# A change to a kernel

A Trainium2 kernel in raw Bass. Each change is traced through the code before it is run; then its result is given, and at the end why.

## The inputs

The reference program's inputs, by name, type and shape:

~~~text
x: float32 [2500, 512]
src: int32 [40000]
dst: int32 [40000]
edge_type_10: int32 [40000]
edge_weight: float32 [40000]
L0_gnn_Wq: float32 [2, 512, 512]
L0_gnn_bq: float32 [2, 512]
L0_gnn_Wk: float32 [2, 512, 512]
L0_gnn_bk: float32 [2, 512]
L0_gnn_Wv: float32 [2, 512, 512]
L0_gnn_bv: float32 [2, 512]
L0_gnn_Ws: float32 [2, 512, 512]
L0_gnn_bs: float32 [2, 512]
L0_gnn_W1: float32 [512, 1024]
L0_gnn_b1: float32 [1024]
L0_gnn_W2: float32 [1024, 512]
L0_gnn_b2: float32 [512]
L0_gnn_ln_g: float32 [512]
L0_gnn_ln_b: float32 [512]
~~~

## The kernel

This version passes the check below. Parts that the changes do not touch are left out, as marked.

~~~python
import concourse.bass as bass
from concourse import mybir
from contextlib import ExitStack
F32 = mybir.dt.float32
F32R = mybir.dt.float32r
U8 = mybir.dt.uint8
BF16 = mybir.dt.bfloat16
I32 = mybir.dt.int32
ALU = mybir.AluOpType
ACT = mybir.ActivationFunctionType
AX = mybir.AxisListType
P = 128
NODES, EDGES, C, HEADS, LAYERS = 2500, 40000, 512, 8, 2
HID = 2 * C
D = C // HEADS
KC = C // P
# ... lines 17 to 19 left out
TPS = 2
# ... lines 21 to 27 left out
STEPS = SCORE_STEPS
TILES = STEPS * TPS
CHUNKS = P // HEADS
CT = -(-FINE // CHUNKS)
SCORED = CT * CHUNKS
SLOTS = CT * P
HALF = 8
TAIL = SCORE_STEPS % HALF
BODY = 2 * HALF
USES = BODY + 1
HALVES = -(-STEPS // HALF)
LISTED = HALVES * HALF
MIXED = -(-STEPS // BODY)
LONE = BLOCKS + BLOCKS % 2
RING, V_RING = HALF, BODY
# ... lines 43 to 49 stand in the diff
XS = 4
LOCALS = 4
BIASES = 4
KEY_BIAS = slice(96, 98)
NONE = 255
# ... lines 55 to 57 left out
BIG = 1e30
PAD_DST = 1 << 20
EPS = 1e-5
assert TILES == FINE and LISTED * TPS <= SCORED and LONE // TPS <= STEPS // BODY
assert SCORED <= FINE_TABLE and SCORED == -(-SCORE_STEPS // HALF) * HALF * TPS
Q_BY = 5
assert all(-(-i * FINE_ROWS // BLOCKS) // TPS >= HALF * (i - 1) + Q_BY for i in range(1, BLOCKS))
class Shared:
    pass
class Phase:
    def __init__(self, nc, stack, tag):
        self.nc, self.stack, self.tag, self.sems = nc, stack, tag, []
    def sb(self, name, shape, dt=F32):
        return self.stack.enter_context(self.nc.sbuf_tensor(f"{self.tag}_{name}", shape, dt))
    def ps(self, name, shape):
        return self.stack.enter_context(self.nc.psum_tensor(f"{self.tag}_{name}", shape, F32))
    def sem(self, name):
        self.sems.append(self.nc.alloc_semaphore(f"{self.tag}_{name}"))
# ... lines 76 to 81 left out
    def link(ins):
        count[0] += 1
        ins.then_inc(sem, 1)
        eng.wait_ge(sem, count[0])
    return link
def eight_values(nc, engine, row, n, largest):
    return nc.values_load_multi_w_load_instructions(
        row[0:1, bass.ds(n, HALF)], engines=[engine], min_val=0, max_val=largest,
        skip_runtime_bounds_check_because="made on the chip as the number of a block, below BLOCKS for every step")[1]
def build_constants(nc, k):
    with ExitStack() as stack:
        ph = Phase(nc, stack, "const")
# ... lines 94 to 96 left out
        with nc.Block() as block:
            @block.gpsimd
            def _(pool):
                nc.gpsimd.iota(row_i[:], pattern=[[1, P]], base=0, channel_multiplier=0).then_inc(iotas_done, 1)
                nc.gpsimd.iota(col_i[:], pattern=[[0, 1]], base=0, channel_multiplier=1).then_inc(iotas_done, 1)
            @block.vector
            def _(dve):
# ... lines 104 to 107 left out
                nc.vector.tensor_copy(k.iota_row[:], row_i[:])
                link(nc.vector.tensor_copy(k.iota_col[:], col_i[:]))
                link(nc.vector.tensor_scalar(k.ident[:], k.iota_row[:], k.iota_col[:, 0:1], None, ALU.is_equal))
# ... lines 111 to 118 left out
def first_keys(nc, k):
    with ExitStack() as stack:
        ph = Phase(nc, stack, "keys0")
        KS = 4
        w_k = [ph.sb(f"w_k_{part}", [P, KC, C], F32R) for part in ("hi", "lo")]
# ... lines 124 to 129 left out
        flat_xt = lambda b, part: xt[:, b % XS, part].rearrange("p c n -> p (c n)")
# ... lines 131 to 140 left out
        first, size, begins, ends_at = (ph.sb(n, [P, BLOCKS]) for n in ("first", "size", "begins", "ends_at"))
# ... lines 142 to 145 left out
        before, sizes_before = ph.sb("before", [P, BLOCKS, BLOCKS]), ph.sb("sizes_before", [P, 2, BLOCKS, BLOCKS])
# ... lines 147 to 159 left out
        spare = 3 * SLOTS + 2
# ... lines 161 to 171 left out
        fresh, of_first, of_last = (marks[:, i * (SLOTS + 2):i * (SLOTS + 2) + n] for i, n in enumerate((SLOTS + 1, SLOTS, SLOTS)))
# ... lines 173 to 178 left out
        xt_ps = [ph.ps(f"xt_ps{i}", [P, C]) for i in range(2)]
        out_ps = [ph.ps(f"out_ps{i}", [P, C]) for i in range(2)]
# ... lines 181 to 191 left out
        dst_in, steps, counted, summed = (ph.sem(n) for n in ("dst_in", "steps", "counted", "summed"))
# ... lines 193 to 214 left out
        with nc.Block() as block:
            @block.sync
            def _(sp):
# ... lines 218 to 225 left out
                for b in range(BLOCKS):
# ... lines 227 to 247 left out
                    if b == BLOCKS - 2:
                        sp.wait_ge(fresh_known, 1)
                        sp.dma_start(k.fresh_d, fresh).then_inc(k.marks_out, 16)
# ... lines 251 to 261 left out
            def _(pool):
                pool.wait_ge(w_hi, 1)
                nc.gpsimd.tensor_tensor(k.wq[1][:], raw[:, 1], k.wq[0][:].bitcast(F32), ALU.subtract).then_inc(w_lo, 1)
                nc.gpsimd.memset(k.edge[:], 0.0).then_inc(edge_cleared, 1)
# ... lines 266 to 287 left out
            def _(pe):
                def turn(b):
# ... lines 290 to 346 left out
                for b in range(1, BLOCKS):
# ... lines 348 to 353 left out
                    if b == 1:
                        pe.wait_ge(counted, 1)
                        nc.tensor.matmul(small[:, 0:BLOCKS + 1], k.ones[:], count[:], start=True, stop=True).then_inc(summed, 1)
# ... lines 357 to 365 left out
            def _(act):
                def load_x(b):
                    act.dma_start(x[:, b % XS, :], k.x[b * P:(b + 1) * P, :]).then_inc(x_in[b % XS], 16)
                def high_part(b):
# ... lines 370 to 373 left out
                    nc.scalar.activation(flat_xt(b, 0), xt_ps[b % 2][:], ACT.Copy).then_inc(hi_ready, 1)
# ... lines 375 to 387 left out
                def spread_keys():
                    act.wait_ge(tables_taken, 1)
                    nc.scalar.copy(key8, by_chunk.unsqueeze(3).to_broadcast([P, CT, CHUNKS, HEADS])).then_inc(keys_ready, 1)
# ... lines 391 to 426 left out
            def _(dve):
# ... lines 428 to 430 left out
                def low_part(b):
                    dve.wait_ge(hi_ready, b + 1)
                    v.tensor_tensor(flat_xt(b, 1), xt_ps[b % 2][:], flat_xt(b, 0).bitcast(F32), ALU.subtract).then_inc(lo_ready, 1)
                def take_keys(b):
# ... lines 435 to 440 left out
                    v.tensor_tensor(k_out[:, u, :], out_ps[b % 2][:], bias_k[:], ALU.add).then_inc(out_done, 1)
# ... lines 442 to 453 left out
                def sizes():
                    dve.wait_ge(summed, 1)
# ... lines 456 to 572 left out
                def tile_numbers():
# ... lines 574 to 576 left out
                    dve.sem_inc(keys_known, 1)
# ... lines 578 to 603 left out
                def scale_starts():
                    v.tensor_scalar(fresh, starts, -BIG, None, ALU.mult).then_inc(fresh_known, 1)
# ... lines 606 to 689 left out
def gather_rows(nc, k, pool, table, rows, sources, index, held, first_index, wait_index, asked, arrived, rows_used, used, steps, begun=0):
# ... lines 691 to 696 left out
    def gather_half(half, turn, times, n_steps=HALF):
        wait_index(half, turn, times)
        for s in range(n_steps):
            pool.wait_ge(rows_used, used(half, turn, times, s))
            pool.sem_inc(asked, 1)
            slot = (HALF * turn + s) % ring
            for t in range(TPS):
                at = bass.IndirectOffsetOnAxis(ap=index[:, turn, s * TPS + t:s * TPS + t + 1], axis=0)
                nc.gpsimd.indirect_dma_start(rows[:, slot, t, :], None, table, at).then_inc(arrived[slot], 16)
    for turn in range(begun, turns if begun else 0):
        gather_half(turn, turn, 0)
    with pool.Fori(1 if begun else 0, halves // turns) as it:
        for turn in range(turns):
            gather_half(turns * it + turn, turn, it)
    for turn in range(halves % turns):
# ... lines 712 to 714 left out
def score(nc, k, layer):
    with ExitStack() as stack:
        ph = Phase(nc, stack, f"score{layer}")
# ... lines 718 to 725 left out
        if later:
            with ExitStack() as early:
                early.enter_context(nc.sbuf_tensor("score_pad", [P, BLOCKS * 2 * C - 2 * KC * C], F32))
                w_raw = early.enter_context(nc.sbuf_tensor("score_w_raw", [P, 2, KC, C], F32))
        q = ph.sb("q", [P, BLOCKS * 2 * C], F32R)
        hot = ph.sb("hot", [P, 2, PAIR], F32R)
# ... lines 732 to 755 left out
        with nc.Block() as block:
            @block.gpsimd
            def _(pool):
                gather_rows(nc, k, pool, k.k_d, rows, k.src_t[:], index, 1, first_index,
                            lambda half, turn, times: pool.wait_ge(index_ready, half + 1), asked, k.k_in, multiplied, lambda half, turn, times, s: HALF * half + s + 1, SCORE_STEPS)
# ... lines 761 to 768 left out
            def _(sp):
                def load_local(pair, slot):
                    sp.dma_start(local[:, slot, :], k.local_d[bass.ds(sp.snap(pair * PAIR), PAIR)].partition_broadcast(P)
                                 ).then_inc(local_in[slot], 16)
# ... lines 773 to 779 left out
                def store_skip(half, place):
                    node = first_node(place)
                    sp.wait_ge(skip_done, half + 1)
                    sp.dma_start(k.skip_d[layer][bass.ds(node, P), :], skip[:]).then_inc(skip_stored, 16)
# ... lines 784 to 805 left out
                def load_matrix(i):
                    sp.dma_start(w_raw[:, i], matrices[i][layer].rearrange("(c p) n -> p c n", p=P)).then_inc(w_raw_in[i], 16)
# ... lines 808 to 838 left out
            def _(pe):
                pe.sem_inc(q_ready, RING)
# ... lines 841 to 857 left out
                def body(it, sides):
                    for h in range(len(sides)):
# ... lines 860 to 862 left out
                        for s in range(HALF if len(sides) == 2 else TAIL):
# ... lines 864 to 866 left out
                            if s % HOT_STEPS == 0:
                                pe.wait_ge(hot_ready, PAIRS * half + s // HOT_STEPS + 1)
# ... lines 869 to 894 left out
            def _(dve):
                def multiply(step, s, times):
                    dve.wait_ge(k.k_in[s % RING], 16 * TPS * (gathered_before[s % RING] + times))
                    dve.wait_ge(q_ready, step)
                    dve.wait_ge(dve_summed, step)
                    nc.vector.tensor_tensor(prod[:, s % PRODS], q_ps[s % 2][:], rows[:, s % RING], ALU.mult
                                            ).then_inc(multiplied, 1)
                def add_up(n, step, s):
                    dve.wait_ge(multiplied, step)
                    nc.vector.tensor_reduce(
                        k.edge[:, bass.ds(n * TPS + 1, TPS), :],
                        prod[:, s % PRODS].rearrange("p t (h d) -> p t h d", d=D), AX.X, ALU.add
# ... lines 907 to 916 left out
                dve.sem_inc(index_ready, 1)
                dve.sem_inc(multiplied, RING)
                dve.sem_inc(dve_summed, PRODS + RING)
                dve.sem_inc(v_stored, 16)
                dve.sem_inc(v_done, 1)
                dve.sem_inc(skip_done, 1)
# ... lines 923 to 926 left out
                def body(it, sides, weights=False):
                    for h in range(len(sides)):
                        half = 2 * it + h
                        n = BODY * it + HALF * h
                        ends = len(sides) == 1
                        steps = TAIL if ends else HALF
                        step = None
                        for s in range(steps):
                            before, step = step, dve.snap(n + (s + RING + 1))
                            multiply(step, s, half + 1)
# ... lines 937 to 947 left out
                        add_up(n + steps - 1, step, steps - 1)
# ... lines 949 to 957 left out
            def _(act):
# ... lines 959 to 965 left out
                def one_hot(pair, part, slot, times):
                    act.wait_ge(local_in[part], 16 * times)
                    nc.scalar.activation(hot[:, slot, :], local[:, part, :], ACT.Square, bias=k.iota_col[:, 0:1], scale=-1.0
                                         ).then_inc(squared, 1)
                    act.wait_ge(squared, pair + 1)
                    nc.scalar.activation(hot[:, slot, :], hot[:, slot, :].bitcast(F32), ACT.Relu, bias=k.ones[:, 0:1], scale=-1.0
# ... lines 972 to 982 left out
                def body(it, sides, weights=False):
                    ends = len(sides) == 1
                    for s in range(TAIL if ends else BODY):
                        half = 2 * it + s // HALF
                        n = BODY * it + s
                        if s % HOT_STEPS == HOT_STEPS - 1 and not (ends and s >= TAIL - 2 * HOT_STEPS + 1):
                            ahead = s % HALF // HOT_STEPS + 2
# ... lines 990 to 1004 left out
def soften_collect(nc, k, layer):
    more = layer + 1 < LAYERS
    with ExitStack() as stack:
        ph = Phase(nc, stack, f"coll{layer}")
        ph.sb("rows_room", [P, V_RING, TPS, C])
        rows = k.v_ring
        seeds = [ph.sb(f"seeds{i}", [1, HEADS, CHUNKS]) for i in range(2)]
        carry = [ph.sb(f"carry{i}", [1, HEADS, CHUNKS]) for i in range(2)]
        carry_ch = [ph.sb(f"carry_ch{i}", [1, CHUNKS, HEADS]) for i in range(2)]
        carry_col = ph.sb("carry_col", [P, 2])
        TURNS = 2 * V_RING // HALF
# ... lines 1016 to 1032 stand in the diff
                raw = once.enter_context(nc.sbuf_tensor("coll_raw", [P, 2, KC // 2, C], F32))
                rows_raw = once.enter_context(nc.sbuf_tensor("coll_rows_raw", [BIASES, C], F32))
                rows_hi, rows_lo = (once.enter_context(nc.sbuf_tensor(f"coll_rows_{part}", [BIASES, C], F32R)) for part in ("hi", "lo"))
            xt = ph.sb("xt", [P, 2, 2, KC, P], F32R)
            x, skip = ph.sb("x", [P, C]), ph.sb("skip", [P, C])
            k_out = ph.sb("k_out", [P, 2, C])
            flat_xt = lambda u, part: xt[:, u, part].rearrange("p c n -> p (c n)")
            half_rows = lambda i: slice(i * KC // 2, (i + 1) * KC // 2)
            matrices, split_at = (k.Wk, k.Wq), (w_k, k.wq)
            bias_rows = (k.bq, k.bv, k.bs, k.bk)
# ... lines 1043 to 1058 stand in the diff
        carry_ready, carry_turned = ph.sem("carry_ready"), ph.sem("carry_turned")
        first_met, max_known, others_in = ph.sem("first_met"), ph.sem("max_known"), ph.sem("others_in")
        less_max, raised, back, steps = ph.sem("less_max"), ph.sem("raised"), ph.sem("back"), ph.sem("steps")
        e_known, cleared, fresh_in = ph.sem("e_known"), ph.sem("cleared"), ph.sem("fresh_in")
        gathered_before = [layer * -(-(STEPS - r) // V_RING) for r in range(V_RING)]
# ... lines 1064 to 1067 left out
        hot_ready, ev_dve, ev_act = ph.sem("hot_ready"), ph.sem("ev_dve"), ph.sem("ev_act")
        summed, added = ph.sem("summed"), ph.sem("added")
        e_taken, e_placed = ph.sem("e_taken"), ph.sem("e_placed")
        if more:
# ... lines 1072 to 1077 left out
        LOOPS = STEPS // BODY
        LAST_STEPS = STEPS % BODY
        READY = 2
        assert HALVES == 2 * LOOPS + 1 == BLOCKS - 1 + READY and LAST_STEPS < HALF and LAST_STEPS % HOT_STEPS == 0
        def steps_by(j, lone):
            pure = (j + 1) * (TILES - lone) // (BLOCKS * TPS)
            return pure + next(n for n in range(lone // TPS + 1) if n == lone // TPS or BODY * n - n >= pure)
        assert all(steps_by(j, lone) <= HALF * (j + READY) for j in range(BLOCKS - 1) for lone in range(0, LONE + 1, TPS))
        assert all(BODY * (j // 2) < HALF * (j + READY) for j in range(BLOCKS))
        scores = k.edge[:, 1:SCORED + 1, :].rearrange("p (c g) h -> p g c h", g=CT)
# ... lines 1088 to 1097 left out
        with nc.Block() as block:
            @block.gpsimd
            def _(pool):
                gather_rows(nc, k, pool, k.v_d, rows, k.step_src[:], index, TURNS - 1, first_index,
                            lambda half, turn, times: pool.wait_ge(index_in[turn], 16 * (times + 1)), asked, k.v_in, ev_dve,
                            lambda half, turn, times, s: 2 * USES * times + uses_before(turn) + s + 2 - turn % 2, STEPS, 1)
            @block.sync
            def _(sp):
                n = HALF * TPS
                sp.wait_ge(k.marks_out, 16 * 3)
                sp.dma_start(fresh[:, 0:SLOTS + 1], k.fresh_d).then_inc(fresh_in, 16)
                for i in range(2):
                    sp.dma_start(others[i][:], k.others_d[i]).then_inc(others_in, 16)
                def load(half, turn):
                    sp.dma_start(index[:, turn, :], k.step_src[:, bass.ds(half * n, n)]).then_inc(index_in[turn], 16)
                def load_when_free(half, turn, times=None):
                    count = USES + uses_before(turn - (TURNS - 1))
                    sp.wait_ge(ev_dve, count if times is None else 2 * USES * times + count)
                    load(half, turn % TURNS)
                def load_raw(m, i):
                    w = matrices[m][layer + 1].rearrange("(c p) n -> p c n", p=P)
# ... lines 1119 to 1121 left out
                def load_skip(j):
                    node = first_node(j)
                    wait_from(sp, x_ready, j)
                    sp.dma_start(skip[:], k.skip_d[layer][bass.ds(node, P), :]).then_inc(skip_in, 16)
# ... lines 1126 to 1134 left out
                def blocks_in(half, turn, times=None):
                    if times is not None:
                        load_when_free(half + (TURNS - 1), turn + TURNS - 1, times)
                    elif half + TURNS - 1 < HALVES:
                        load_when_free(half + TURNS - 1, half + TURNS - 1)
                    store_xt(half - (READY + 1), (turn + READY + 1) % 2)
                    if times is not None or half >= READY + 2:
                        store_k(half - (READY + 2), (turn + READY) % 2)
                    load_skip(half - (READY - 1))
                for turn in range(TURNS - 1):
                    sp.sem_inc(index_in[turn], 16)
                sp.wait_ge(first_index, 1)
                load(TURNS - 1, TURNS - 1)
                if not more:
                    with sp.Fori(1, HALVES // TURNS) as it:
                        for turn in range(TURNS):
                            load_when_free(TURNS * it + turn, turn, it)
                    for half in range(HALVES // TURNS * TURNS, HALVES):
                        load_when_free(half, half)
                else:
# ... lines 1155 to 1157 left out
                    for i, b in enumerate(bias_rows):
                        sp.dma_start(rows_raw[i:i + 1, :], b[layer + 1:layer + 2, :]).then_inc(rows_in, 16)
# ... lines 1160 to 1163 left out
                    for i in range(BIASES):
                        for part, at in ((rows_hi, 32 * i), (rows_lo, 32 * i + 1)):
                            sp.dma_start(k.bias[at:at + 1, :].bitcast(F32), part[i:i + 1, :].bitcast(F32)).then_inc(rows_put, 16)
# ... lines 1167 to 1172 left out
                    with sp.Fori(1, 4) as it:
                        for turn in range(4):
                            blocks_in(4 * it + turn, turn, it)
# ... lines 1176 to 1186 left out
            def _(pe):
                for n, piece in enumerate(PIECES):
                    pe.wait_ge(sorted_out, n + 1)
                    for g in piece:
                        last = nc.tensor.matmul(big[:, g * P:(g + 1) * P], fwd[:, g * P:(g + 1) * P], k.ident[:], is_transpose=True,
# ... lines 1192 to 1194 left out
                nc.tensor.matmul(small[0:1, 0:P], fwd[:, SLOTS - 1:SLOTS], k.ident[:], start=True, stop=True)
                nc.tensor.matmul(small[0:1, P:2 * P], bwd[:, 0:1], k.ident[:], start=True, stop=True).then_inc(ends_turned, 1)
# ... lines 1197 to 1202 left out
                for n in range(QUARTS + 1):
                    if n < QUARTS:
                        at = slice(n * QUART * P, min((n + 1) * QUART, CT) * P)
                        pe.wait_ge(max_known, n + 1)
                        nc.tensor.matmul(big[:, at], minus_ident[:], bwd[:, at], start=False, stop=True, skip_group_check=True).then_inc(less_max, 1)
                    if n > 0:
# ... lines 1209 to 1212 left out
                        for i in range(g, min(g + QUART, CT)):
                            last = nc.tensor.transpose(back_bank(n - 1)[:, (i - g) * P:(i - g + 1) * P], bwd[:, i * P:(i + 1) * P], k.ident[:])
                        last.then_inc(back, 1)
                def turn(j):
                    pe.wait_ge(x_ready, j + 1)
                    pe.wait_ge(lo_ready, j + 1)
                    for c in range(KC):
                        last = nc.tensor.transpose(xt_ps[:, c * P:(c + 1) * P], x[:, c * P:(c + 1) * P], k.ident[:])
                    last.then_inc(x_turned, 1)
                def key_product(j, u, items):
                    for i in items:
# ... lines 1224 to 1227 left out
                        last = side_product(nc, out_ps[u], xt[:, u], w_k, k.bias[KEY_BIAS, :], k.ones[KEY_BIAS, :].bitcast(F32R), c, m)
                        if i == SIDE - 1:
                            last.then_inc(product, 1)
                def body(it, turns, products, n_steps=BODY):
                    for s in range(n_steps):
                        h = s // HALF
                        if s % HOT_STEPS == 0:
                            pe.wait_ge(hot_ready, BODY // HOT_STEPS * it + s // HOT_STEPS + 1)
                        step = pe.snap(USES * it + (s + 2 + USES))
                        pe.wait_ge(ev_dve, step)
                        pe.wait_ge(ev_act, step)
                        for t in range(TPS):
                            u = t if s == 0 else s + 1
                            if s == 0 or t == 0:
                                if s > 0 and uses_since(u) == n_sums:
                                    pe.wait_ge(added, step)
                                else:
                                    pe.wait_ge(added, USES * it + (u + 1 + USES + n_sums - uses_since(u)))
                            m = hot[:, s // HOT_STEPS % HOTS, (s % HOT_STEPS) * TPS + t, :]
                            for part in range(2):
                                last = nc.tensor.matmul(sums[sum_slots[u]][:, part, :], m,
                                                        ev[:, s % EVS, t, part * AGG // 2:(part + 1) * AGG // 2],
                                                        start=s == 0 or t == 0, stop=s == 0 or t == TPS - 1)
                            if s == 0 or t == TPS - 1:
                                last.then_inc(summed, 1)
                        if products[h]:
                            each = 2 if n_steps == BODY else -(-SIDE // n_steps)
                            key_product(2 * it + h - (READY + 1), (h + READY + 1) % 2,
                                        range(each * (s % HALF), min(each * (s % HALF) + each, SIDE)))
                        if turns[h] and s % HALF == 5:
                            turn(2 * it + h - READY)
                if not more:
                    with pe.Fori(0, LOOPS) as it:
                        body(it, (False, False), (False, False))
                    body(LOOPS, (False,), (False,), LAST_STEPS)
                else:
# ... lines 1264 to 1266 left out
                    with pe.Fori(3, LOOPS) as it:
                        body(it, (True, True), (True, True))
                    body(LOOPS, (True,), (True,), LAST_STEPS)
                    key_product(BLOCKS - 2, 0, range(SIDE))
                    turn(BLOCKS - 1)
                    key_product(BLOCKS - 1, 1, range(SIDE))
            @block.vector
            def _(dve):
                dve.sem_inc(ev_dve, USES)
                link = chain(dve, steps)
                v = nc.vector
                scan = lambda out, flags, data, first: v.tensor_tensor_scan(out, flags, data, first, ALU.add, ALU.max)
                before, after = fresh[:, 0:SLOTS], fresh[:, 1:SLOTS + 1]
                by_tile = fwd[:].rearrange("p (g c h) -> p g c h", g=CT, h=HEADS)
# ... lines 1281 to 1284 left out
                first = -BIG
                for n, piece in enumerate(PIECES):
                    at = slice(piece[0] * P, (piece[-1] + 1) * P)
                    dve.wait_ge(turned, n + 1)
                    link(scan(fwd[:, at], before[:, at], big[:, at], first))
                    first = fwd[:, at.stop - 1:at.stop]
                scan(flip(bwd), flip(after), flip(fwd), -BIG).then_inc(ends_ready, 1)
# ... lines 1292 to 1298 left out
                last_f = small[0:1, 0:P].rearrange("p (c h) -> p h c", h=HEADS)
                first_b = small[0:1, P:2 * P].rearrange("p (c h) -> p h c", h=HEADS)
# ... lines 1301 to 1311 left out
                for n in range(QUARTS + 1):
                    if n < QUARTS:
                        at = quarters[n]
                        v.scalar_tensor_tensor(bwd[:, at], others[0][:, at], carry_col[:, 0:1], bwd[:, at], ALU.add, ALU.max
                                               ).then_inc(first_met, 1)
                    if 0 < n <= QUARTS:
                        at = quarters[n - 1]
                        dve.wait_ge(first_met, n)
                        v.scalar_tensor_tensor(bwd[:, at], others[1][:, at], carry_col[:, 1:2], bwd[:, at], ALU.add, ALU.max
# ... lines 1321 to 1332 stand in the diff
                    dve.wait_ge(k.v_in[s % V_RING], 16 * TPS * (gathered_before[s % V_RING] + times))
# ... lines 1334 to 1340 stand in the diff
                def add(it, u, own):
                    at = block_sums(own).rearrange("p (b n) -> p b n", b=2)
                    dve.wait_ge(summed, USES * it + (u + EVS + 1))
                    dve.wait_ge(added, USES * it + (u + USES + n_sums))
                    nc.vector.tensor_tensor(at, at, sums[sum_slots[u]], ALU.add).then_inc(added, 1)
                def weight_low(m, i):
                    dve.wait_ge(w_hi, 2 * m + i + 1)
                    hi, lo = (part[:, half_rows(i)] for part in split_at[m])
                    v.tensor_tensor(lo, raw[:, i], hi.bitcast(F32), ALU.subtract).then_inc(w_lo, 1)
                def rows_low():
                    dve.wait_ge(rows_high, 1)
                    v.tensor_tensor(rows_lo[:], rows_raw[:], rows_hi[:].bitcast(F32), ALU.subtract).then_inc(rows_split, 1)
                def assemble(j, own, part):
                    sums_at, total = (block_sums(own)[:, at] for at in (slice(0, C), slice(C, AGG)))
                    if part == 0:
# ... lines 1356 to 1358 left out
                    elif part == 1:
                        dve.wait_ge(x_steps, 3 * j + 2)
                        wait_from(dve, x_turned, j)
                        v.tensor_tensor(x[:].rearrange("p (h d) -> p h d", h=HEADS), sums_at.rearrange("p (h d) -> p h d", h=HEADS),
                                        inv[:].unsqueeze(2).to_broadcast([P, HEADS, D]), ALU.mult).then_inc(x_steps, 1)
                    else:
                        dve.wait_ge(x_steps, 3 * j + 3)
                        dve.wait_ge(skip_in, 16 * (j + 1))
                        v.tensor_tensor(x[:], x[:], skip[:], ALU.add).then_inc(x_ready, 1)
                def low_part(j, u):
                    dve.wait_ge(hi_ready, j + 1)
                    v.tensor_tensor(flat_xt(u, 1), xt_ps, flat_xt(u, 0).bitcast(F32), ALU.subtract).then_inc(lo_ready, 1)
                dve.sem_inc(summed, EVS)
# ... lines 1372 to 1384 stand in the diff
                    last = n_steps < BODY
# ... lines 1386 to 1393 stand in the diff
                            add(it, 0, owners[0])
                            add(it, 1, dve.value_load(k.mixed_block[0:1, bass.ds(it, 1)], min_val=0, max_val=BLOCKS - 1))
                        else:
                            add(it, s + 1, owners[at])
# ... lines 1398 to 1404 stand in the diff
                        if weights and s == 6:
                            rows_low()
                        if blocks[h]:
                            j = 2 * it + h - READY
                            if at == 1:
                                dve.wait_ge(added, USES * it + (uses_before(h) + USES + n_sums))
                                own = node_block(dve, j)
                                assemble(j, own, 0)
                            if at in (2, 3):
                                assemble(j, own, at - 1)
                            if at == 7 or s == n_steps - 1:
                                low_part(j, (h + READY) % 2)
                if not more:
                    with dve.Fori(0, LOOPS) as it:
                        body(it, (False, False), False)
                    body(LOOPS, (False,), False, LAST_STEPS)
                else:
                    body(0, (False, False), True)
                    body(1, (True, True), False)
                    with dve.Fori(2, LOOPS) as it:
                        body(it, (True, True), False)
                    body(LOOPS, (True,), False, LAST_STEPS)
                    j = BLOCKS - 1
                    dve.wait_ge(added, USES * LOOPS + LAST_STEPS + 1 + USES + n_sums)
                    own = node_block(dve, j)
                    for part in range(3):
                        assemble(j, own, part)
                    low_part(j, 1)
            @block.scalar
            def _(act):
                act.sem_inc(ev_act, USES)
                nc.scalar.activation(k.work[:], k.ones[:, 0:1].to_broadcast([P, BLOCKS * AGG]), ACT.Copy, scale=0.0
                                     ).then_inc(cleared, 1)
                for n in range(QUARTS + 1):
                    if n < QUARTS:
                        at = slice(n * QUART * P, min((n + 1) * QUART, CT) * P)
                        act.wait_ge(less_max, n + 1)
                        nc.scalar.activation(bwd[:, at], big[:, at], ACT.Exp, scale=float(D) ** -0.5).then_inc(raised, 1)
                    if n > 0:
# ... lines 1444 to 1446 left out
                        nc.scalar.activation(scores[:, g:g + m],
                                             back_bank(n - 1)[:, 0:m * P].rearrange("p (g c h) -> p g c h", g=m, h=HEADS),
# ... lines 1449 to 1453 left out
                def take_e(u, i, entry):
                    ins = nc.scalar.copy(e_now[:, u, i * TPS:(i + 1) * TPS, :], k.edge[:, bass.ds(entry, TPS), :])
                    if i == HALF - 1:
                        ins.then_inc(e_taken, 1)
                def take_two(entry, other):
                    for i, at in enumerate((entry, other)):
                        nc.scalar.copy(e_now[:, 0, i:i + 1, :], k.edge[:, bass.ds(at, 1), :])
# ... lines 1461 to 1466 left out
                def high_part(j, u, stored):
# ... lines 1468 to 1470 left out
                    nc.scalar.activation(flat_xt(u, 0), xt_ps, ACT.Copy).then_inc(hi_ready, 1)
                def take_k(j, u, stored):
                    act.wait_ge(product, j + 1)
                    wait_from(act, k_stored[u], stored)
                    nc.scalar.activation(k_out[:, u, :], out_ps[u], ACT.Copy).then_inc(k_taken, 1)
                def body(it, highs, takes, weights, n_steps=BODY):
                    last = n_steps < BODY
                    for s in range(n_steps):
                        h, at = s // HALF, s % HALF
# ... lines 1480 to 1490 stand in the diff
                                if h == 1 and i == 0:
                                    take_two(next_entries[0], other_entry(it + 1))
                                else:
                                    take_e(1 - h, i, next_entries[i])
# ... lines 1495 to 1508 left out
                if not more:
                    with act.Fori(0, LOOPS) as it:
                        body(it, none, none, False)
                    body(LOOPS, none, none, False, LAST_STEPS)
                else:
# ... lines 1514 to 1516 left out
                    with act.Fori(3, LOOPS) as it:
                        body(it, (True, True), (True, True), False)
                    body(LOOPS, (True,), (True,), False, LAST_STEPS)
# ... lines 1520 to 1526 left out
        if layer == 0:
            ph.give_back()
def finish(nc, k):
# ... lines 1530 to 1533 left out
    with ExitStack() as stack:
        ph = Phase(nc, stack, "mlp")
        w1 = [ph.sb(f"w1{part}", [P, KC, HID], F32R) for part in ("hi", "lo")]
        w2 = [ph.sb(f"w2{part}", [P, FC, C], F32R) for part in ("hi", "lo")]
# ... lines 1538 to 1546 left out
        inv = ph.sb("inv", [P, GB, HEADS])
# ... lines 1548 to 1553 left out
        with ExitStack() as early:
            raw_t = early.enter_context(nc.sbuf_tensor("mlp_raw", [P, PIECES, KC, C], F32))
# ... lines 1556 to 1561 left out
        split = [[part[:, :, i * C:(i + 1) * C] for part in w1] for i in range(2)]
        split += [[part[:, i * KC:(i + 1) * KC, :] for part in w2] for i in range(2)]
# ... lines 1564 to 1574 left out
        with nc.Block() as block:
            @block.sync
            def _(sp):
# ... lines 1578 to 1616 left out
            def _(pool):
# ... lines 1618 to 1646 left out
            def _(dve):
# ... lines 1648 to 1659 left out
                def first_norms(g):
# ... lines 1661 to 1673 left out
                    dve.sem_inc(skip_free, 1)
# ... lines 1675 to 1729 left out
                def last_norms(pair):
# ... lines 1731 to 1744 left out
                    if pair[1] % GB == GB - 1:
                        dve.sem_inc(enc_free, 1)
# ... lines 1747 to 1778 left out
            def _(act):
# ... lines 1780 to 1824 left out
            def _(pe):
                def turn(g, i):
# ... lines 1827 to 1881 left out
def graph_attention(nc, x, src, dst, Wq, bq, Wk, bk, Wv, bv, Ws, bs, W1, b1, W2, b2, ln_g, ln_b, out):
# ... lines 1883 to 1892 left out
    with ExitStack() as stack:
        ph = Phase(nc, stack, "all")
        k.ident, k.iota_row, k.ones = (ph.sb(n, [P, P]) for n in ("ident", "iota_row", "ones"))
# ... lines 1896 to 1898 left out
        with ExitStack() as graph:
# ... lines 1900 to 1910 left out
            k.v_in = [gr.sem(f"v_in{i}") for i in range(V_RING)]
            k.marks_out = gr.sem("marks_out")
            k.edge = gr.sb("edge", [P, SCORED + 2, HEADS])
# ... lines 1914 to 1946 left out
~~~

## The check

Each version is built for the chip and then run in the instruction-level simulator with its race detector on. The run must end, and the outputs must be finite and agree with the reference within bounds. A version can fail by a data race, a semaphore race, a deadlock, NaN or inf, wrong values, a read of memory that it has not written, or a refusal by the build. The simulator fills memory that was never written with NaN and refuses most reads of bytes that still belong to an earlier tile.

## Change 1, to the kernel above

~~~diff
--- before.py
+++ after.py
@@ -43,7 +43,8 @@
 EARLY = HALF
 assert EARLY * TPS * C == 2 * 2 * KC * C
 PRODS = 2
-EVS = 4
+EV_SLOTS, WEIGH_AHEAD = (4, 8), (2, 6)
+SUM_TURNS = ((2,) * 8 + (1,), (4, 4, 3, 3, 3))
 HOT_STEPS, HOTS = 2, 4
 PAIR = HOT_STEPS * SE
 AGG = C + HEADS
@@ -1016,17 +1017,26 @@
         index = ph.sb("index", [P, TURNS, HALF * TPS], I32)
         with ExitStack() as early:
             others = [early.enter_context(nc.sbuf_tensor(f"coll{layer}_others{i}", [P, SLOTS], BF16)) for i in range(2)]
+            if not more:
+                fresh, fwd = (early.enter_context(nc.sbuf_tensor(f"coll{layer}_{n}", [P, w], dt))
+                              for n, w, dt in (("fresh", SLOTS + 2, BF16), ("fwd", SLOTS, F32)))
+        EVS, AHEAD = EV_SLOTS[layer], WEIGH_AHEAD[layer]
+        assert BODY % EVS == 0 and AHEAD < EVS
         hot = ph.sb("hot", [P, HOTS, HOT_STEPS * TPS, P])
         ev = ph.sb("ev", [P, EVS, TPS, AGG])
         e_now = ph.sb("e_now", [P, 2, HALF * TPS, HEADS])
-        assert HOTS * HOT_STEPS * TPS * P + EVS * TPS * AGG + 2 * HALF * TPS * HEADS >= 2 * SLOTS
+        if not more:
+            e_held = ph.sb("e_held", [P, 2, HALF * TPS, HEADS])
+        assert HOTS * HOT_STEPS * TPS * P + EVS * TPS * AGG + 2 * HALF * TPS * HEADS >= (2 if more else 3) * SLOTS + 1
         local_now = ph.sb("local_now", [P, TILES])
         order_up = ph.sb("order_up", [1, BLOCKS], I32)
         inv = ph.sb("inv", [P, HEADS])
         minus_ident = ph.sb("minus_ident", [P, P])
         with ExitStack() as early:
-            fresh, fwd, bwd = (early.enter_context(nc.sbuf_tensor(f"coll{layer}_{n}", [P, w], dt))
-                               for n, w, dt in (("fresh", SLOTS + 2, BF16), ("fwd", SLOTS, F32), ("bwd", SLOTS, F32)))
+            if more:
+                fresh, fwd = (early.enter_context(nc.sbuf_tensor(f"coll{layer}_{n}", [P, w], dt))
+                              for n, w, dt in (("fresh", SLOTS + 2, BF16), ("fwd", SLOTS, F32)))
+            bwd = early.enter_context(nc.sbuf_tensor(f"coll{layer}_bwd", [P, SLOTS], F32))
         if more:
             w_k = [ph.sb(f"w_k_{part}", [P, KC, C], F32R) for part in ("hi", "lo")]
             with ExitStack() as once:
@@ -1043,16 +1053,20 @@
         banks = ph.ps("banks", [P, 8, 512])
         flat_banks = banks[:].rearrange("p b n -> p (b n)")
         big, small, cols = flat_banks[:, 0:6 * 512], banks[:, 6, 0:2 * P], banks[:, 6, 2 * P:2 * P + 2]
-        n_sums = 2 if more else 3
+        n_sums = max(SUM_TURNS[layer])
         sums = [banks[:, 2 * i:2 * i + 2, 0:AGG // 2] for i in range(n_sums)]
-        sum_slots = [u % n_sums for u in range(USES)]
+        sum_slots = [slot for turn in SUM_TURNS[layer] for slot in range(turn)]
+        assert len(sum_slots) == USES
         def uses_since(u):
             return next(d for d in range(1, USES + 1) if sum_slots[(u - d) % USES] == sum_slots[u])
         def uses_before(half):
             return USES * (half // 2) + half % 2 * (HALF + 1)
         out_ps, xt_ps = [banks[:, 4, :], banks[:, 5, :]], banks[:, 6, :]
-        e_ps = banks[:, 7, 0:2 * HALF * TPS * HEADS].rearrange("p (u t h) -> p u t h", u=2, h=HEADS)
-        iota_ps = banks[:, 7, 512 - P:512]
+        if more:
+            e_at = banks[:, 7, 0:2 * HALF * TPS * HEADS].rearrange("p (u t h) -> p u t h", u=2, h=HEADS)
+            iota = banks[:, 7, 512 - P:512]
+        else:
+            e_at, iota = e_held[:], k.iota_row[:]
         sorted_out, turned, minus_known = ph.sem("sorted_out"), ph.sem("turned"), ph.sem("minus_known")
         PIECES = (range(0, 8), range(8, CT))
         ends_ready, ends_turned = ph.sem("ends_ready"), ph.sem("ends_turned")
@@ -1321,12 +1335,12 @@
                                                ).then_inc(max_known, 1)
                 def one_hot(pair, slot):
                     n = HOT_STEPS * TPS
-                    nc.vector.tensor_tensor(hot[:, slot], iota_ps.unsqueeze(1).to_broadcast([P, n, P]),
+                    nc.vector.tensor_tensor(hot[:, slot], iota.unsqueeze(1).to_broadcast([P, n, P]),
                                             local_now[:, bass.ds(pair * n, n)].unsqueeze(2).to_broadcast([P, n, P]),
                                             ALU.is_equal).then_inc(hot_ready, 1)
                 def place_e(half, u):
                     dve.wait_ge(e_taken, half + 1)
-                    nc.vector.tensor_copy(e_ps[:, u], e_now[:, u]).then_inc(e_placed, 1)
+                    nc.vector.tensor_copy(e_at[:, u], e_now[:, u]).then_inc(e_placed, 1)
                 def weigh(n, s, times, half):
                     if s % HALF == 0:
                         dve.wait_ge(e_placed, half + 1)
@@ -1334,7 +1348,7 @@
                     nc.vector.tensor_tensor(
                         ev[:, s % EVS, :, 0:C].rearrange("p t (h d) -> p t h d", d=D),
                         rows[:, s % V_RING].rearrange("p t (h d) -> p t h d", d=D),
-                        e_ps[:, s // HALF, s % HALF * TPS:(s % HALF + 1) * TPS, :].unsqueeze(3).to_broadcast([P, TPS, HEADS, D]),
+                        e_at[:, s // HALF, s % HALF * TPS:(s % HALF + 1) * TPS, :].unsqueeze(3).to_broadcast([P, TPS, HEADS, D]),
                         ALU.mult).then_inc(ev_dve, 2 if s == 0 else 1)
                 def block_sums(node_block):
                     return k.work[:, bass.ds(node_block * AGG, AGG)]
@@ -1372,13 +1386,14 @@
                 dve.sem_inc(added, USES + n_sums)
                 if more:
                     dve.sem_inc(lo_ready, 1)
-                link(v.tensor_copy(iota_ps, k.iota_row[:]))
+                if more:
+                    link(v.tensor_copy(iota, k.iota_row[:]))
                 one_hot(0, 0)
                 one_hot(1, 1)
                 dve.wait_ge(cleared, 1)
                 place_e(0, 0)
-                weigh(0, 0, 1, 0)
-                weigh(1, 1, 1, 0)
+                for n in range(AHEAD):
+                    weigh(n, n, 1, 0)
                 for pair in range(2, HOTS - 1):
                     one_hot(pair, pair)
                 def body(it, blocks, weights, n_steps=BODY):
@@ -1386,8 +1401,8 @@
                     for s in range(n_steps):
                         n = BODY * it + s
                         h, at = s // HALF, s % HALF
-                        if not (last and s >= n_steps - 2):
-                            weigh(n + 2, (s + 2) % BODY, it + (s + 2) // V_RING + 1, 2 * it + (s + 2) // HALF)
+                        if not (last and s >= n_steps - AHEAD):
+                            weigh(n + AHEAD, (s + AHEAD) % BODY, it + (s + AHEAD) // V_RING + 1, 2 * it + (s + AHEAD) // HALF)
                         if at == 0:
                             owners = eight_values(nc, mybir.EngineType.DVE, k.block_row, n, BLOCKS - 1)
                         if s == 0:
@@ -1398,7 +1413,7 @@
                         pair = s // HOT_STEPS
                         if s % HOT_STEPS == HOT_STEPS - 1 and not (last and pair + HOTS - 1 >= n_steps // HOT_STEPS):
                             one_hot(BODY // HOT_STEPS * it + pair + HOTS - 1, (pair + HOTS - 1) % HOTS)
-                        if at == 5 and not last:
+                        if at == HALF - AHEAD - 1 and not last:
                             place_e(2 * it + h + 1, 1 - h)
                         if weights and at in (2, 4):
                             weight_low(h, at // 2 - 1)
@@ -1480,11 +1495,13 @@
                         half = 2 * it + h
                         if at == 0:
                             act.wait_ge(e_taken, half + 1)
-                        act.wait_ge(summed, USES * it + (s + EVS - 2 if s >= EVS else s + EVS - 3))
+                        act.wait_ge(summed, USES * it + (s + 2 if s >= EVS else s + 1))
                         nc.scalar.activation(ev[:, s % EVS, :, C:AGG], e_now[:, h, at * TPS:(at + 1) * TPS, :], ACT.Copy
                                              ).then_inc(ev_act, 2 if s == 0 else 1)
                         if at == 1 and not last:
                             wait_from(act, e_placed, half)
+                            if EVS > HALF // 2:
+                                act.wait_ge(ev_act, USES * it + (USES + uses_before(h)))
                             next_entries = entries(half + 1)
                         if 1 <= at <= 4 and not last:
                             for i in (2 * at - 2, 2 * at - 1):
~~~

### Trace

1. The hunks in order.
- Constants: the global `EVS = 4` becomes `EV_SLOTS`, `WEIGH_AHEAD` and `SUM_TURNS`, one entry per layer.
- SBUF: in layer 1, `fresh` and `fwd` move into the early region under `hot`/`ev`; `e_held` is added; `ev` has 8 slots.
- PSUM: `n_sums` and `sum_slots` change (4 sums in layer 1, banks 0 to 7); `e_at` and `iota` move to SBUF in layer 1.
- DVE: `one_hot`, `place_e` and `weigh` read the new names; the `link` copy of iota goes in layer 1; weighing runs `AHEAD` steps ahead; `place_e` moves to `at == HALF - AHEAD - 1`.
- ACT: the `summed` wait is rewritten; a self-wait on `ev_act` is added in layer 1.

2. Layer 0. `SUM_TURNS[0]` gives 0,1 eight times and then 0, which is the old `u % 2` over 17 uses. EVS is 4, AHEAD is 2, and `place_e` stays at 5. The ACT wait gives s+2 and s+1, equal to the old values. Layer 0 is unchanged.

3. Does weighing 6 ahead run past the last step? Only the last body has a guard, so body 9 at s = 10..15 weighs steps 160..165. If `LAST_STEPS` were 4, the waits on `k.v_in` for steps 164 and 165 would never be met. The lines that define FINE are left out, but other lines fix the number. Inside `body`, PE calls `turn` only at `s % HALF == 5`. In layer 0, `body(LOOPS, (True,), (True,), LAST_STEPS)` must turn block 2·10−2 = 18 before `turn(BLOCKS - 1)`. With 2500 nodes in blocks of 128, BLOCKS is 20, and the HALVES assert gives LOOPS = 10. So `LAST_STEPS` is at least 6, and being below 8 and even, it is 6. STEPS is 166, TILES 332, CT 21, SLOTS 2688. Steps 160..165 all exist, and the last body weighs nothing because s >= 0 always holds.

4. Sums in layer 1. The slots are 0123 0123 012 012 012, 17 in all. Use U needs the add of use U−d, so `added` must reach 17+4+U−d+1, which is exactly `u + 1 + USES + n_sums - uses_since(u)`.
- u=0: d=3 (u=14 before it), threshold 19.
- u=3: d=13 (u=7 of the previous trip), threshold 12 on the first trip, under the initial 21.
- u=7 and u=10: d=4, and `step` = s+2+17 = u+18 is the same value.
- u=11 to 16: d=3.
Every reuse is held behind its add. Each part has its own bank (260 of 512 columns), so one group's start never clears another open group's bits, which the Trainium skill says happens per bank and quadrant.

5. Slot 3 occupies banks 6 and 7. Who else is there? `small` and `cols` lie in bank 6, and `back_bank` is defined out of sight. `xt_ps` and `out_ps` have callers only under `more`, and `e_at` and `iota` have left bank 7. The first write to slot 3 is at step 2, behind `pe.wait_ge(ev_act, step)`. ACT issues those increments after its `back_bank` reads, and its queue is strict FIFO by the Trainium skill. The `small` reads by DVE precede the carries, which precede `max_known`, `less_max` and the Exp. Early traffic in these banks is finished before then.

6. Reuse of `ev`, 8 slots, written by DVE. At body step s, DVE weighs s+6 into the slot of step s−2. The add of step s−1 has already waited on `summed`, so PE has finished s−2. First trips: the prologue fills slots 0..5, s=0 fills 6, s=1 fills 7, and s=2 overwrites slot 0 after the adds of step 0. In the middle, s=10 with it=3 writes the next body's step 0 into slot 0, last read at step 8. This holds, and the row wait has `times` = it+2, as the ring needs.

7. Reuse of `ev` by ACT. After step s, `summed` is EVS+17·it+s+2. For s>=8, step s−8 gives 17·it+s+2; for s<8, the previous trip's step s+8 gives 17·it+s+1. Both match the code. At it=0 the largest early threshold is 8, which `dve.sem_inc(summed, EVS)` supplies. PE cannot add to `summed` before that, since it waits on weighs that DVE issues later.

8. `e_at` and possible deadlock. At `at == 1` of half H, DVE has just weighed its seventh position and then waits for `e_taken` at H+2. Can ACT supply this? It must pass `at` = 4, which needs `summed` for a step 8 back, already done by PE. It also needs the `e_placed` wait for half; `wait_from` is out of sight, but place_e(H−1) ran in half H−2. The `ev` copy at `at == 1` precedes these waits, so PE step 1 is not blocked. Then s=2 weighs the next half after `e_placed` H+2. The slot overwritten belonged to H−1, whose last weigh was a half earlier. For half 20, `place_e` runs at it=9, s=9, before s=10. No cycle appears.

9. The new ACT wait is `USES * it + (USES + uses_before(h))`. After the previous half `ev_act` is 17+17·it+(0 or 9), exactly this. The increments are all ACT's own and already issued, so it orders ACT's reads of `e_now[:, 1-h]` before their overwrite and cannot hang.

10. The SBUF overlay. Early bytes per partition are others 5376+5376, `fresh` 5380 and `fwd` 10752: 26884 in all. `hot` takes 8192 and `ev` 33280, so the reads that matter are those of others, `fresh` and `fwd`. The printed last readers of `fwd` and `fresh` are the DVE scans and the PE `small` matmul that signals `ends_turned`. The first `ev` writes follow `e_taken`, which follows the Exp and the whole maximum. No printed line reads `fwd` after that; lines 1292 to 1311 are partly out of sight.

11. The removed `link`. Did it order `one_hot(0, 0)` against the last reads of others? Slots 0 and 1 of `hot` are bytes 0..4095, inside `others[0]` (0..5375). The last `dve.wait_ge(first_met, n)` with n=QUARTS covers every read of `others[0]`. Slot 2 reaches `others[1]`, but is written after `place_e` has waited on `e_taken`. Iota itself now comes from `k.iota_row`, written in the constants phase. The lost wait leaves nothing open.

12. Operands and space. `weigh` and `one_hot` now have two SBUF inputs starting at partition 0, so the different-quadrant hazard in the Trainium skill does not arise. Layer 1 from `hot` on grows by 16640+1024 while 16132 leaves the `bwd` region; layer 0's `w_k`, `xt`, `x`, `skip` and `k_out` there (about 32 KiB) exceed what follows in layer 1. The gather and index waits on `ev_dve` only fire sooner.

13. Weighing up. No fault stands. The riskiest new access is the weigh of steps 160..165 from the unguarded body, closed by `if turns[h] and s % HALF == 5`, which forces `LAST_STEPS` to 6. Next is `ev` over `fwd`, closed by `dve.wait_ge(e_taken, half + 1)`. The residue is in the unseen `back_bank` and carry lines. A pass is expected.

Verdict before the run: it passes the check (chance of passing: 84 in 100).

### Result

The version passed the check. It also gave the right result on a Trainium2 chip.

## Why change 1 passed

A near version failed with a data race:

~~~text
PsumBankConflict: PSUM bank conflict (core 0): PE WRITE(coll0_banks) and the earlier DVE READ(coll0_banks) both use PSUM bank 3, partitions 0-31, and nothing orders them: the earlier instruction is DVE instruction #644 and engine PE is only synchronized with DVE instructions through #640.
Prior Instruction I-6738 : DVE TensorTensor wait:S[graph_v_in3]>=32 out=[dt.float32@coll0_ev_set+3120:[[4160, 128], [520, 2], [1, 512]]] in=[dt.float32@v_ring0_set+3072:[[16384, 128], [1, 1024]], dt.float32@coll0_banks_set+1584:[[4096, 128], [1, 16], [0, 64]]] op=AluOpType.mult  update:S[coll0_ev_dve]++1
[cut]
~~~

From that version to this one (the hunks that bear on the fault; 4 others are left out):

~~~diff
--- before.py
+++ after.py
@@ -44,6 +44,6 @@
 assert EARLY * TPS * C == 2 * 2 * KC * C
 PRODS = 2
-EV_SLOTS, WEIGH_AHEAD = (4, 8), (3, 6)
-SUM_BANK, SUM_TURNS = (3, 0), ((4, 4, 3, 3, 3), (6, 6, 5))
+EV_SLOTS, WEIGH_AHEAD = (4, 8), (2, 6)
+SUM_TURNS = ((2,) * 8 + (1,), (4, 4, 3, 3, 3))
 HOT_STEPS, HOTS = 2, 4
 PAIR = HOT_STEPS * SE
@@ -1026,4 +1026,6 @@
         ev = ph.sb("ev", [P, EVS, TPS, AGG])
         e_now = ph.sb("e_now", [P, 2, HALF * TPS, HEADS])
+        if not more:
+            e_held = ph.sb("e_held", [P, 2, HALF * TPS, HEADS])
         assert HOTS * HOT_STEPS * TPS * P + EVS * TPS * AGG + 2 * HALF * TPS * HEADS >= (2 if more else 3) * SLOTS + 1
         local_now = ph.sb("local_now", [P, TILES])
@@ -1051,21 +1053,19 @@
         banks = ph.ps("banks", [P, 8, 512])
         flat_banks = banks[:].rearrange("p b n -> p (b n)")
-        base = SUM_BANK[layer] * 512
         big, small, cols = flat_banks[:, 0:6 * 512], banks[:, 6, 0:2 * P], banks[:, 6, 2 * P:2 * P + 2]
-        sum_at = lambda slot: base + 2 * HALF * TPS * HEADS + slot * AGG
+        n_sums = max(SUM_TURNS[layer])
+        sums = [banks[:, 2 * i:2 * i + 2, 0:AGG // 2] for i in range(n_sums)]
         sum_slots = [slot for turn in SUM_TURNS[layer] for slot in range(turn)]
-        REUSE = min(SUM_TURNS[layer])
         assert len(sum_slots) == USES
-        assert all(sum_slots[u] != sum_slots[(u - d) % USES] for u in range(USES) for d in range(1, REUSE))
-        assert sum_at(max(sum_slots) + 1) <= 8 * 512 - P
-        def sum_parts(slot):
-            first = sum_at(slot)
-            edge = (first // 512 + 1) * 512 - first
-            return ((first, 0, edge), (first + edge, edge, AGG - edge))
+        def uses_since(u):
+            return next(d for d in range(1, USES + 1) if sum_slots[(u - d) % USES] == sum_slots[u])
         def uses_before(half):
             return USES * (half // 2) + half % 2 * (HALF + 1)
-        out_ps, xt_ps = [banks[:, 0, :], banks[:, 1, :]], banks[:, 2, :]
-        e_ps = flat_banks[:, base:base + 2 * HALF * TPS * HEADS].rearrange("p (u t h) -> p u t h", u=2, h=HEADS)
-        iota_ps = banks[:, 7, 512 - P:512]
+        out_ps, xt_ps = [banks[:, 4, :], banks[:, 5, :]], banks[:, 6, :]
+        if more:
+            e_at = banks[:, 7, 0:2 * HALF * TPS * HEADS].rearrange("p (u t h) -> p u t h", u=2, h=HEADS)
+            iota = banks[:, 7, 512 - P:512]
+        else:
+            e_at, iota = e_held[:], k.iota_row[:]
         sorted_out, turned, minus_known = ph.sem("sorted_out"), ph.sem("turned"), ph.sem("minus_known")
         PIECES = (range(0, 8), range(8, CT))
@@ -1251,10 +1251,15 @@
                         pe.wait_ge(ev_dve, step)
                         pe.wait_ge(ev_act, step)
-                        pe.wait_ge(added, step)
                         for t in range(TPS):
                             u = t if s == 0 else s + 1
+                            if s == 0 or t == 0:
+                                if s > 0 and uses_since(u) == n_sums:
+                                    pe.wait_ge(added, step)
+                                else:
+                                    pe.wait_ge(added, USES * it + (u + 1 + USES + n_sums - uses_since(u)))
                             m = hot[:, s // HOT_STEPS % HOTS, (s % HOT_STEPS) * TPS + t, :]
-                            for into, at, n in sum_parts(sum_slots[u]):
-                                last = nc.tensor.matmul(flat_banks[:, into:into + n], m, ev[:, s % EVS, t, at:at + n],
+                            for part in range(2):
+                                last = nc.tensor.matmul(sums[sum_slots[u]][:, part, :], m,
+                                                        ev[:, s % EVS, t, part * AGG // 2:(part + 1) * AGG // 2],
                                                         start=s == 0 or t == 0, stop=s == 0 or t == TPS - 1)
                             if s == 0 or t == TPS - 1:
@@ -1344,14 +1349,13 @@
                         ev[:, s % EVS, :, 0:C].rearrange("p t (h d) -> p t h d", d=D),
                         rows[:, s % V_RING].rearrange("p t (h d) -> p t h d", d=D),
-                        e_ps[:, s // HALF, s % HALF * TPS:(s % HALF + 1) * TPS, :].unsqueeze(3).to_broadcast([P, TPS, HEADS, D]),
+                        e_at[:, s // HALF, s % HALF * TPS:(s % HALF + 1) * TPS, :].unsqueeze(3).to_broadcast([P, TPS, HEADS, D]),
                         ALU.mult).then_inc(ev_dve, 2 if s == 0 else 1)
                 def block_sums(node_block):
                     return k.work[:, bass.ds(node_block * AGG, AGG)]
                 def add(it, u, own):
-                    at = block_sums(own)
-                    new = sum_at(sum_slots[u])
+                    at = block_sums(own).rearrange("p (b n) -> p b n", b=2)
                     dve.wait_ge(summed, USES * it + (u + EVS + 1))
-                    dve.wait_ge(added, USES * it + (u + USES + REUSE))
-                    nc.vector.tensor_tensor(at, at, flat_banks[:, new:new + AGG], ALU.add).then_inc(added, 1)
+                    dve.wait_ge(added, USES * it + (u + USES + n_sums))
+                    nc.vector.tensor_tensor(at, at, sums[sum_slots[u]], ALU.add).then_inc(added, 1)
                 def weight_low(m, i):
                     dve.wait_ge(w_hi, 2 * m + i + 1)
~~~

The place most easily broken is the bank holding the edge weights that `weigh` reads: DVE reads them ahead while PE writes sums. In layer 0, `e_at = banks[:, 7, 0:...]` is bank 7, while `SUM_TURNS[0]` uses two slots, banks 0 to 3, and `out_ps`, `xt_ps` take 4 to 6. In layer 1, four slots fill banks 0 to 7, so `e_at, iota = e_held[:], k.iota_row[:]` moves those reads to SBUF. Reuse of the sum banks themselves waits through `pe.wait_ge(added, ...)`.

The near version packed them: with `SUM_BANK` 3, `e_ps` starts at column 1536 and slot 0 at 1792, so columns 1792 to 2047 of slot 0 share bank 3 with `e_ps`. The message's DVE read at 1584 is 1536 + 48, the weights of step 3. The PE instruction is cut; likely it is slot 0's first matmul part, the only sum write there. At step 0 `pe.wait_ge(ev_dve, step)` needs only `weigh(0, ...)`, not the read three steps ahead.

The deciding rule is the PSUM skill page's: two engines on one bank and quadrant collide even at different addresses. The message enforces the same. Here no PE sum write shares the weights' bank. The near version on a chip: not run.

The trace in hindsight. The forecast was right. Steps 4 and 5 decided it: each sum part has its own bank, and "`e_at` and `iota` have left bank 7"; for layer 0, step 2's unchanged layout carries the same point. Step 8 is false in "DVE has just weighed its seventh position": at `at == 1`, s+6 is 7 counted from zero, the eighth and last position of the half. Its conclusion stands. Step 10 is off in one detail: the `small` matmul that signals `ends_turned` reads `bwd`, and the one before it reads `fwd`; its conclusion is not touched, since PE completes matmuls in order. Steps 5, 8 and 10 rested partly on left-out lines (`back_bank`, `wait_from`, the carry code). The pass leaves no checker fault in those. Step 13 ranked the weigh of steps 160 to 165 as riskiest, whereas the near run shows the bank of the weights was the tighter point.

To carry over. When matmul sums are repacked across PSUM banks, list for each bank every tensor another engine reads there, including weights read several steps ahead, and find the wait that orders each pair, or keep them in separate banks or SBUF.
